# A change to a kernel

A Trainium2 kernel in raw Bass. Each change is traced through the code before it is run; then its result is given, and at the end why.

## The inputs

From the reference program:

~~~python
kernel_name = 'mk_flamingo_gated_d4_seqx_r8_c6f1cf'
~~~

The reference program's inputs, by name, type and shape:

~~~text
x: float32 [4, 256, 128]
ctx_1024: float32 [4, 256, 128]
mask_BxSxS2_bk0: bool [4, 256, 256]
g_xattn: float32 [4]
g_ffn: float32 [4]
L0_xattn_Wq: float32 [128, 128]
L0_xattn_Wk: float32 [128, 128]
L0_xattn_Wv: float32 [128, 128]
L0_xattn_Wo: float32 [128, 128]
L0_ffn_W_Q: float32 [128, 128]
L0_ffn_W_K: float32 [128, 128]
L0_ffn_W_O: float32 [128, 128]
L0_ffn_W_inv: float32 [128, 128]
L0_ffn_V_fwd: float32 [8, 128, 64]
L0_ffn_W_fwd: float32 [8, 128, 64]
L0_ffn_U_fwd: float32 [8, 128, 64]
L0_ffn_b_fwd: float32 [8, 128]
L0_ffn_V_inv: float32 [8, 128, 64]
L0_ffn_W_inv_exp: float32 [8, 128, 64]
L0_ffn_U_inv: float32 [8, 128, 64]
L0_ffn_b_inv: float32 [8, 128]
L0_ffn_router_w1: float32 [128, 128]
L0_ffn_router_b1: float32 [128]
L0_ffn_router_w2: float32 [8, 128]
L0_ffn_router_b2: float32 [8]
L0_ffn_alpha_bi: float32 []
L0_ffn_expert_bias: float32 [8]
L1_xattn_Wq: float32 [1024, 128]
L1_xattn_Wkv: float32 [2048, 128]
L1_xattn_Wo: float32 [128, 1024]
L1_xattn_nbias: float32 [1]
L1_ffn_centroids: float32 [8, 128]
L1_ffn_gamma: float32 [8, 128]
L1_ffn_beta: float32 [8, 128]
L1_ffn_W1: float32 [8, 512, 128]
L1_ffn_b1: float32 [8, 512]
L1_ffn_W2: float32 [8, 128, 512]
L1_ffn_b2: float32 [8, 128]
L2_ffn_kernel: float32 [128, 128]
L2_ffn_bias: float32 [128]
L2_ffn_a: float32 [128, 16]
L2_ffn_b: float32 [16, 128]
L3_xattn_ln_l_w: float32 [128]
L3_xattn_ln_l_b: float32 [128]
L3_xattn_ln_c_w: float32 [128]
L3_xattn_ln_c_b: float32 [128]
L3_xattn_Wq: float32 [128, 1024]
L3_xattn_Wkv: float32 [128, 2048]
L3_xattn_Wo: float32 [1024, 128]
L3_xattn_bo: float32 [128]
L3_ffn_gate_w: float32 [8, 128]
L3_ffn_gate_k: float32 [8, 128, 512]
L3_ffn_up_k: float32 [8, 128, 512]
L3_ffn_down_k: float32 [8, 512, 128]
L3_ffn_sh_gate: float32 [128, 256]
L3_ffn_sh_up: float32 [128, 256]
L3_ffn_sh_down: float32 [256, 128]
~~~

## The kernel

This version passes the check below. Parts that the changes do not touch are left out, as marked.

~~~python
from contextlib import ExitStack
import numpy as np
import concourse.bass as bass
from concourse import mybir
F32 = mybir.dt.float32
F32R = mybir.dt.float32r
U32 = mybir.dt.uint32
I32 = mybir.dt.int32
U8 = mybir.dt.uint8
ALU = mybir.AluOpType
ACT = mybir.ActivationFunctionType
AX = mybir.AxisListType
P = 128
B, S, D = 4, 256, 128
T = B * S
NT = T // P
# ... lines 17 to 20 left out
GH = P // BLK
NG = H // GH
DH8 = D // H
# ... lines 24 to 34 left out
for _name, _width in (
    ("ident", P), ("wv0", P), ("one_rows", 1), ("inv_n", 2 * NT),
    ("iota", E), ("gates", 8), ("nbias", 1), ("alpha", 1), ("rb2", E), ("ebias", E), ("rb1", 1),
# ... lines 38 to 51 left out
SLOTS = 256
TILES = (2 * T + (E - 1) * (SLOTS - 1)) // SLOTS
ROW = 132
FAR = 1 << 20
W_ROUTE = 3 * P + E + TILES
NF = 4
class Order:
    def __init__(self, eng, sem):
        self.eng, self.sem = eng, sem
        self.base, self.i, self.per, self.local = 0, None, 0, 0
    def loop(self, i, per):
        self.i, self.per, self.local = i, per, 0
    def end(self, passes):
        assert self.local == self.per, (self.local, self.per)
        self.base += passes * self.per
        self.i, self.per, self.local = None, 0, 0
    def done(self, ins):
        ins.then_inc(self.sem, 1)
        if self.i is None:
            self.base += 1
        else:
            self.local += 1
        return ins
    def wait(self):
        self.eng.wait_ge(self.sem, self.base if self.i is None else self.i * self.per + (self.base + self.local))
    def step(self, ins):
        self.done(ins)
        self.wait()
# ... lines 80 to 82 left out
        self.sem, self.per, self.passes = sem, per, passes
    def at(self, call, i, k):
        return i * self.per + (call * self.per * self.passes + k + START)
def build(nc, x, ctx_tok, ctx_t, mask, small, wa0, wf0, wb1, wf1, sel, wb3, wf3, spreads, route, blank, out):
    stack = ExitStack()
    with stack:
        def sb(name, shape, dt=F32):
            return stack.enter_context(nc.sbuf_tensor(name, shape, dt))
        def sem(name):
            return stack.enter_context(nc.semaphore(name))
        sm = sb("small_operands", [P, N_SMALL])
        res = sb("residual", [P, NT, D])
        xn = sb("normed_tokens", [P, NT, D])
        xf = sb("normed_t", [P, T])
        xh = sb("normed_t_high", [P, T], F32R)
        xl = sb("normed_t_low", [P, T], F32R)
        out_t = sb("sublayer_out_t", [P, T])
        ctok = sb("context_tokens", [P, NT, D])
        ch = sb("context_t_high", [P, T], F32R)
        cl = sb("context_t_low", [P, T], F32R)
        gate = sb("tanh_gates", [P, 8])
        mask_u8 = sb("mask_bytes", [P, 2 * T], U8)
# ... lines 105 to 114 left out
        raw_a = sb("raw_a", [P, E * W_F1])
# ... lines 116 to 118 left out
        RSEL = (NQ * W_B, CAP + 2 * T)
# ... lines 120 to 158 left out
        s_out = sem("stored")
        s_pcl, s_clear = sem("parts_cleared"), sem("feed_forward_cleared")
        s_res = sem("residual_done")
# ... lines 162 to 166 left out
        def norm_stats(order, t0, z, src):
            for t in range(t0, t0 + 4):
                order.done(nc.vector.bn_stats(stats[:, t, :], src[:, t, :]))
            order.wait()
            for t in range(t0, t0 + 4):
                order.done(nc.vector.bn_aggr(z.mv[:, t, :], stats[:, t, :]))
            order.wait()
# ... lines 174 to 195 left out
        def norm_dve_tokens(dve, order, n, src, dst, meanwhile=None, tail=None, first=0, early=None):
# ... lines 197 to 233 left out
        def norm_act(act, m, f32=True, high=None, w=None, b=None, k=6, done=None):
            for h in range(2):
                act.wait_ge(s_xt, 2 * m + h + 1)
                act.wait_ge(s_xs, 2 * splits(m) if done is None else done)
# ... lines 238 to 244 left out
        def norm_dve_split(dve, order, m, hi, lo, from_bank=True, k=6, between=None):
# ... lines 246 to 267 left out
        def back_half(dve, order, r, n, h, signal=None):
            dve.wait_ge(s_rt, 2 * r + h + 1)
            t = res[:, 4 * h:4 * h + 4, :].rearrange("p t d -> p (t d)")
            ins = nc.vector.scalar_tensor_tensor(out=t, in0=bank(6 + h), scalar=gate[:, n:n + 1], in1=t,
# ... lines 272 to 289 left out
        a_p += [raw_a[:, 6144 + 1024 * k:7168 + 1024 * k] for k in range(2)]
# ... lines 291 to 507 left out
        def small_operands_act(act):
# ... lines 509 to 511 left out
            nc.scalar.activation(a_w[0], raw_a[:, RA0:RA0 + 2 * P], ACT.Copy).then_inc(s_aw, 1)
            nc.scalar.activation(half(ch, 1), half(out_t, 1), ACT.Copy).then_inc(s_ch, 1)
        def small_operands_pool(pool):
            pool.wait_ge(s_aw, 1)
            nc.gpsimd.tensor_tensor(a_w[1], raw_a[:, RA0:RA0 + 2 * P], a_w[0].bitcast(F32), ALU.subtract).then_inc(s_aw, 1)
# ... lines 517 to 519 left out
        def small_act(act, c):
# ... lines 521 to 541 left out
            def sums(x):
                at("pv", 2 * x + 2)
                nc.scalar.activation(half(a_raw, x % 2), bank(4), ACT.Copy).then_inc(A["raw"].sem, 1)
            def weights(x, k):
                u = UNITS[k]
                at("s", 4 * x + k + 1)
                nc.scalar.activation(a_p[u], bank(2 * (u % 2), 2), ACT.Exp,
                                     scale=float(1.0 / np.sqrt(np.float32(DH8)))).then_inc(A["p"].sem, 1)
            def slot(x):
                ahead = x + 2 < STEPS
                if x:
                    sums(x - 1)
# ... lines 554 to 579 left out
            sums(STEPS - 1)
# ... lines 581 to 597 left out
        def small_dve(dve, order, c, queried, asides):
# ... lines 599 to 617 left out
            def normalise(x):
                at("rt", x + 1)
                h = x % 2
                sums = bank(5).rearrange("p (t j c) -> p t j c", t=4, j=GH)
                rec = a_rec[:, 4 * h:4 * h + 4, :]
                order.step(nc.vector.reciprocal(rec, sums[:, :, :, DH8]))
                nc.vector.tensor_tensor(
                    a_att[:, 4 * h:4 * h + 4, (x // 2) * BLK:(x // 2 + 1) * BLK].rearrange("p t (j d) -> p t j d", j=GH),
                    sums[:, :, :, 0:DH8], rec.unsqueeze(3).to_broadcast((P, 4, GH, DH8)), ALU.mult)\
# ... lines 627 to 703 left out
        class Count:
            def __init__(self, name, total):
                self.sem, self.total = sem("w_" + name), total
            def wait(self, eng, c, n):
                if n > 0:
                    eng.wait_ge(self.sem, c * self.total + n)
# ... lines 710 to 720 left out
        w_side = [t[:, a:a + 4096] for t, a in ((raw_b, 8192), (raw_a, 4096))]
        w_rb = [s[:, 0:2048] for s in w_side]
        w_rows = nc.dram_tensor("reciprocal_rows", (2 * 8, S), F32, kind="Internal").ap()
# ... lines 724 to 736 left out
        def wide_first_values_pe(pe, c):
            W["w"].wait(pe, c, 2)
            for n in range(4):
                wide_values(0, n, n)
        def wide_pe(pe, c, m, raw, r0):
            def at(name, n):
                W[name].wait(pe, c, n)
# ... lines 744 to 794 left out
                last.then_inc(W["sp"].sem, 1)
# ... lines 796 to 871 left out
        def wide_first_values_act(act, c):
            for n in range(4):
                W["vp"].wait(act, c, n + 1)
                nc.scalar.activation(w_v[:, 2 * n:2 * n + 2, :].rearrange("p t c -> p (t c)"),
                                     bank(n), ACT.Copy).then_inc(W["va"].sem, 1)
        def wide_act(act, c, func, bias):
            def at(name, n):
                W[name].wait(act, c, n)
# ... lines 880 to 886 left out
            def sums(x):
# ... lines 888 to 901 left out
            def body(i):
                ahead = i < LAST
                for k in range(4):
# ... lines 905 to 907 left out
                    sums(x)
# ... lines 909 to 926 left out
        def wide_pool(pool, c):
            def add(g):
                W["p"].wait(pool, c, g + 1)
                W["dn"].wait(pool, c, g // 2)
# ... lines 931 to 933 left out
            def normalise(i, k):
                W["rb"].wait(pool, c, 32 * (i + 1))
                W["pvc"].wait(pool, c, 4 * i + 4)
# ... lines 937 to 947 left out
        def wide_spread(sp, c, raw, r0):
            for i in range(LAST):
                W["rec"].wait(sp, c, i + 1)
                sp.dma_start(w_rows, w_rec[0:P:DH8, :]).then_inc(W["row"].sem, 16)
                W["row"].wait(sp, c, 16 * (i + 1))
                W["nm"].wait(sp, c, 4 * i)
# ... lines 954 to 956 left out
                if i == 1:
                    W["o"].wait(sp, c, 2)
                    sp.dma_start(raw[:, r0:r0 + 8 * P], spreads).then_inc(s_spread, 16)
                if i == 2 and c == 1:
                    W["o"].wait(sp, c, 4)
                    sp.dma_start(k_route, route).then_inc(s_route, 16)
# ... lines 963 to 967 left out
        def wide_weights_high(dve, c, i, raw, r0):
            qkv = raw[:, i * W_B + r0:i * W_B + r0 + 3 * QW]
            W["qk"].wait(dve, c, 8 * (i - 1))
            nc.vector.tensor_copy(w_w[i % 2][0], qkv).then_inc(W["w"].sem, 1)
        def wide_weights_low(dve, c, i, raw, r0):
            qkv = raw[:, i * W_B + r0:i * W_B + r0 + 3 * QW]
            W["w"].wait(dve, c, 2 * i + 1)
            nc.vector.tensor_tensor(w_w[i % 2][1], qkv, w_w[i % 2][0].bitcast(F32), ALU.subtract).then_inc(W["w"].sem, 1)
        def wide_dve(dve, order, c, raw, r0, between, spare):
            def at(name, n):
                W[name].wait(dve, c, n)
# ... lines 979 to 986 left out
            def bound(g):
# ... lines 988 to 991 left out
                if c == 0:
                    ins = nc.vector.scalar_tensor_tensor(
# ... lines 994 to 1064 left out
        def tokens_in(dve, order, n, src, halves=(0, 1)):
            for h in halves:
                r = res[:, 4 * h:4 * h + 4, :].rearrange("p t d -> p (t d)")
                s = src[:, 4 * h:4 * h + 4, :].rearrange("p t d -> p (t d)")
                order.done(nc.vector.scalar_tensor_tensor(out=r, in0=s, scalar=gate[:, n:n + 1], in1=r,
                                                          op0=ALU.mult, op1=ALU.add))
            order.wait()
# ... lines 1072 to 1075 left out
        def pick_first(order, oh, t1):
            iota = col("iota").unsqueeze(1).to_broadcast((P, NT, E))
            order.step(nc.vector.tensor_scalar(t1, t1, -float(E), None, ALU.mult))
            order.step(nc.vector.tensor_tensor(t1, t1, iota, ALU.add))
# ... lines 1080 to 1084 left out
        def split_stack(order, w, at, last=False):
            hi, lo = stk[:, :, at:at + E], stk[:, :, at + E:at + 2 * E]
            order.step(nc.vector.tensor_copy(hi.bitcast(F32R), w))
            ins = nc.vector.tensor_tensor(lo.bitcast(F32R), w, hi, ALU.subtract)
# ... lines 1089 to 1143 left out
        f_raw = raw_a[:, RF0:RF0 + 2 * NKT * W_F0].rearrange("p (k b c) -> p k b c", k=NKT, b=2)
# ... lines 1145 to 1252 left out
        def f0_scales(dve, order):
            order.done(nc.vector.tensor_scalar(col("inv_n", NT, NT), col("inv_n", NT, NT), col("alpha"), None, ALU.mult))
            order.done(nc.vector.tensor_tensor(rbias, col("rb2"), col("ebias"), ALU.add))
# ... lines 1256 to 1261 left out
        def experts_clear_pool(pool, c, k):
            if k == 0:
                W["qk"].wait(pool, c, 24)
# ... lines 1265 to 1270 left out
        def f0_dve(dve, order):
            dve.wait_ge(s_pcl, 3)
            for b in range(B):
                order.done(nc.vector.tensor_tensor_scan(f_cum[:, b * S:(b + 1) * S], f_ones, xf[:, b * S:(b + 1) * S],
                                                        0.0, ALU.mult, ALU.add))
            order.wait()
# ... lines 1277 to 1346 left out
        def f1_shifts_pe(pe, experts):
            pe.wait_ge(ld["f1"], 16)
            for e in experts:
                for f in range(NF):
                    last = nc.tensor.matmul(ps[:, 5, S + e * NF + f:S + e * NF + f + 1],
                                            raw_a[:, e * W_F1 + f * P:e * W_F1 + (f + 1) * P], col("beta", e, 1),
# ... lines 1353 to 1429 left out
        def f1_piece(dve, i, s, k):
            def expert(base, n):
                return sm[:, bass.ds(i * (2 * n) + (s * n + SMALL[base][0]), n)]
            w1 = raw_a[:, bass.ds(i * (2 * W_F1) + s * W_F1, 512)]
            w2 = raw_a[:, bass.ds(i * (2 * W_F1) + (s * W_F1 + 512), 512)]
# ... lines 1435 to 1439 left out
            elif k == 2:
                dve.wait_ge(G["w"].sem, G["w"].at(0, i, 5 * s + 1))
                ins = nc.vector.scalar_tensor_tensor(out=lo[:, 0:512], in0=w1, scalar=gam,
                                                     in1=hi[:, 0:512].bitcast(F32), op0=ALU.mult, op1=ALU.subtract)
            elif k == 3:
                dve.wait_ge(G["w"].sem, G["w"].at(0, i, 5 * s + 2))
                ins = nc.vector.tensor_tensor(lo[:, 512:1024], w2, hi[:, 512:1024].bitcast(F32), ALU.subtract)
# ... lines 1447 to 1471 left out
            def step(i, n, last_pass=False):
                def at(name, k):
                    dve.wait_ge(G[name].sem, G[name].at(0, i, k))
                s = n // 8
                at("a", n + 1)
                at("dn", n - 3)
                nc.vector.tensor_tensor(g_a[n % 4][1], g_af[n % 4], g_a[n % 4][0].bitcast(F32), ALU.subtract)\
                    .then_inc(G["al"].sem, 1)
                if n % 4 == 1 and n > 1:
                    weigh(dve, i, (n - 5) // 4)
                for k in () if s == 1 and last_pass or n >= 16 else {2: (0, 1), 3: (2,), 4: (3, 4)}.get(n % 8, ()):
                    if k == 0:
                        at("dn", 8 * s)
                        at("cb", s)
                    if s == 0:
                        f1_piece(dve, i, 1, k)
                    else:
                        f1_piece(dve, i + 1, 0, k)
# ... lines 1490 to 1496 left out
                dve.wait_ge(G["dn"].sem, G["dn"].at(0, i, 4 * q + 4))
                dve.wait_ge(G["cc"].sem, G["cc"].at(0, i, s + 1))
                dve.wait_ge(G["acc"].sem, G["acc"].at(0, i, q - 1))
                b2 = sm[:, bass.ds(i * 2 + (s + SMALL["b2"][0]), 1)]
                nc.vector.scalar_tensor_tensor(out=g_t[h], in0=bank(3 + h), scalar=b2, in1=half(g_cw, h),
                                               op0=ALU.add, op1=ALU.mult).then_inc(G["t"].sem, 1)
            step(0, 0)
            step(0, 1)
            routing()
            factors()
            passes(dve, body)
        q_s = [sb(f"quant_{n}", [P, 1]) for n in ("max", "all", "scale", "inverse")]
        q_w = sb("quant_weights", [P, D])
        s_qm, s_qa, s_ql, s_qw = [sem("quant_" + n) for n in ("row_max", "all_max", "low_rank", "ready")]
        def quant_pool(pool):
            pool.wait_ge(s_qm, 1)
            nc.gpsimd.partition_all_reduce(q_s[1][:, :], q_s[0][:, :], P, bass.bass_isa.ReduceOp.max).then_inc(s_qa, 1)
        def quant_pe(pe, k):
            pe.wait_ge(ld["rest"], 16)
            nc.tensor.matmul(ps[:, k, 0:D], col("lora_a"), col("lora_b"), start=True, stop=True).then_inc(s_ql, 1)
        def quant_dve_max(dve):
            nc.vector.tensor_reduce(q_s[0][:, :], col("quant_w"), AX.X, ALU.max, apply_absolute_value=True).then_inc(s_qm, 1)
        def quant_dve(dve, order):
            dve.wait_ge(s_qa, 1)
            dve.wait_ge(s_ql, 1)
            scale, inv, w = q_s[2][:, :], q_s[3][:, :], q_w[:, :]
            order.step(nc.vector.tensor_scalar(scale, q_s[1][:, :], 1.0 / 7.0, None, ALU.mult))
            order.step(nc.vector.reciprocal(inv, scale))
            order.step(nc.vector.tensor_scalar(w, col("quant_w"), inv, None, ALU.mult))
            order.step(nc.vector.tensor_scalar(w, w, ROUND, None, ALU.add))
            order.step(nc.vector.tensor_scalar(w, w, -ROUND, 7.0, ALU.add, ALU.min))
            order.step(nc.vector.tensor_scalar(w, w, -8.0, scale, ALU.max, ALU.mult))
            nc.vector.tensor_tensor(w, w, ps[:, 7, 0:D], ALU.add).then_inc(s_qw, 1)
        DENSE = 12
        UNITS3 = DENSE + 2 * TILES
        K = {n: Count("f3_" + n, t) for n, t in dict(
            w=4, sw=2, gu=UNITS3, sg=UNITS3, a=UNITS3, ah=UNITS3, al=UNITS3, dn=UNITS3, ye=2, yt=2, xt=TILES, xh=TILES,
            xl=TILES, yc=TILES, yk=TILES, ys=TILES).items()}
        s_kh, s_kl, s_hs, s_ls, s_route, s_blank, s_base, s_disp, s_ret = [sem("f3_" + n) for n in (
            "high_split", "low_split", "high_stored", "low_stored", "constants_loaded", "rows_blanked", "base_stored",
            "rows_sent", "rows_added")]
        s_kx, s_oh, s_rank, s_slot, s_eid = [sem("f3_" + n) for n in (
            "rows_staged", "choices_ready", "ranks_product", "slots_ready", "experts_ready")]
        s_wl = [sem(f"f3_tile_weights_{k}") for k in range(3)]
        s_rows = [sem(f"f3_rows_{k}") for k in range(2)]
        k_w = [(wr[:, 3072 * s:3072 * s + 1536], wr[:, 3072 * s + 1536:3072 * s + 3072]) for s in range(2)]
        k_a = [(wr[:, 6144 + 512 * k:6656 + 512 * k], wr[:, 7168 + 512 * k:7680 + 512 * k]) for k in range(2)]
        k_xt = [(wr[:, 8192 + 512 * k:8448 + 512 * k], wr[:, 8448 + 512 * k:8704 + 512 * k]) for k in range(2)]
        k_sg = [wf[:, 512 * k:512 * (k + 1)] for k in range(2)]
        k_af = [wf[:, 1024 + 512 * k:1536 + 512 * k] for k in range(2)]
# ... lines 1547 to 1555 stand in the diff
        k_route = raw_a[:, 1024:1024 + W_ROUTE]
        k_before, k_ones, k_seg = [k_route[:, P * k:P * (k + 1)] for k in range(3)]
        k_per, k_tile_n = k_route[:, 3 * P:3 * P + E], k_route[:, 3 * P + E:]
        def k_temp(a, n):
            return raw_a[:, 1440 + a:1440 + a + n]
        k_run, k_at, k_cmp = k_temp(0, 128), k_temp(128, 128), k_temp(256, TILES * E)
        k_n, k_end, k_first = k_temp(400, E), k_temp(408, E), k_temp(416, E)
        k_slot_f, k_slot = k_temp(424, 2 * NT), k_temp(440, 2 * NT).bitcast(U32)
        k_eid_f, k_eid = k_temp(456, TILES), k_temp(472, TILES).bitcast(I32)
        k_g0 = k_temp(488, NT)
        k_stage = raw_a[:, 2048:2048 + 2 * NT * ROW].rearrange("p (k t c) -> p k t c", k=2, t=NT)
        k_x = [k_stage[:, k, :, 0:D] for k in range(2)]
        k_rows = raw_a[:, 4160:4160 + TILES * 2 * ROW].rearrange("p (j b c) -> p j b c", j=TILES, b=2)
        FULL = [(0, h, f, NF) for h in range(2) for f in range(NF)]
        SHARED = [(1, h, f, 2) for h in range(2) for f in range(2)]
        STEPS3 = FULL + SHARED
        def f3_split_pool(pool):
            pool.wait_ge(ld["f3"], 16)
            for e in range(1, E):
                raw = raw_b[:, e * W_F3:(e + 1) * W_F3]
                if e > 1:
                    pool.wait_ge(s_hs, 16 * (e - 1))
                    pool.wait_ge(s_kl, e - 1)
                nc.gpsimd.tensor_copy(k_high.bitcast(F32R), raw).then_inc(s_kh, 1)
                pool.wait_ge(s_kh, e)
                nc.gpsimd.tensor_tensor(raw.bitcast(F32R), raw, k_high, ALU.subtract).then_inc(s_kl, 1)
        def f3_split_store(sp):
            for e in range(1, E):
                sp.wait_ge(s_kh, e)
                sp.dma_start(k_split[e, :, 0:W_F3], k_high).then_inc(s_hs, 16)
                sp.wait_ge(s_kl, e)
                sp.dma_start(k_split[e, :, W_F3:2 * W_F3], raw_b[:, e * W_F3:(e + 1) * W_F3]).then_inc(s_ls, 16)
        def f3_sync(sp):
            sp.wait_ge(s_disp, 16 * 2 * NT)
# ... lines 1590 to 1601 stand in the diff
                    K["dn"].wait(pool, 0, DENSE + 2 * (j - 3) + 2)
                e = nc.gpsimd.value_load(k_eid[0:1, j:j + 1], min_val=1, max_val=E - 1)
                nc.gpsimd.dma_start(k_wf[j % 3], k_split[bass.ds(e, 1), :, :].rearrange("e p c -> (e p) c").bitcast(F32R))\
# ... lines 1605 to 1620 stand in the diff
            pool.wait_ge(s_slot, 1)
            for k in range(2):
                for t in range(NT):
                    nc.gpsimd.indirect_dma_start(
                        k_disp, bass.IndirectOffsetOnAxis(ap=k_slot[:, k * NT + t:k * NT + t + 1], axis=0), k_stage[:, k, t, :], None,
                        bounds_check=TILES * SLOTS - 1, oob_is_err=False).then_inc(s_disp, 16)
            pool.wait_ge(s_hs, 16 * (E - 1))
            pool.wait_ge(s_ls, 16 * (E - 1))
# ... lines 1629 to 1635 stand in the diff
                if j:
                    back(j - 1)
            back(TILES - 1)
        def f3_pe(pe, m):
            logits_pe(xf, col("gate_w"), 5, ready=2 * m + 1)
            pe.wait_ge(s_xs, 2 * splits(m) + 2)
            def at(name, n):
                K[name].wait(pe, 0, n)
            def up(n):
                s, h, f, nf = STEPS3[n]
                if n == 0:
                    at("w", 4)
                elif n == len(FULL):
                    at("sw", 2)
                at("a", n - 1)
                for k in range(2):
                    c0 = (k * nf + f) * P
                    last = mm3(bank(2 * k + n % 2), [v[:, c0:c0 + P] for v in k_w[s]], (half(xh, h), half(xl, h)))
                last.then_inc(K["gu"].sem, 1)
            def down(n):
                s, h, f, nf = STEPS3[n]
                at("al", n + 1)
                c0 = (2 * nf + f) * P
                if s == 0:
                    last = mm3(bank(4 + h), [v[:, c0:c0 + P] for v in k_w[0]], k_a[n % 2], start=f == 0, stop=f == nf - 1)
                else:
                    for t in range(4):
                        tile = slice(t * P, (t + 1) * P)
                        last = mm3(ps[:, 6 + h, tile], [v[:, tile] for v in k_a[n % 2]], [v[:, c0:c0 + P] for v in k_w[1]],
                                   start=f == 0 and t == 0, stop=f == nf - 1 and t == 3)
                last.then_inc(K["dn"].sem, 1)
            def ranks():
                pe.wait_ge(s_oh, 1)
                pe.wait_ge(s_route, 16)
                for i, w in enumerate((k_before, k_ones)):
# ... lines 1671 to 1691 left out
            def rows_in(j):
                if j in (0, 2):
                    pe.wait_ge(s_rows[j // 2], 16)
                if j == 0:
                    pe.wait_ge(s_res, 2)
                at("xl", j - 1)
                for b in range(2):
                    last = nc.tensor.transpose(ps[:, 5 + j % 2, b * P:(b + 1) * P], k_rows[:, j, b, 0:D], ident)
                last.then_inc(K["xt"].sem, 1)
            def tile_up(n):
# ... lines 1702 to 1706 left out
                for k in range(2):
                    for c in range(2):
                        c0 = (NF * k + 2 * u + c) * P
                        last = mm3(ps[:, 2 * k + n % 2, c * SLOTS:(c + 1) * SLOTS],
                                   [k_wf[j % 3][:, a + c0:a + c0 + P] for a in (0, W_F3)], k_xt[j % 2])
                last.then_inc(K["gu"].sem, 1)
            def tile_down(n):
# ... lines 1714 to 1717 left out
                for c in range(2):
                    c0 = (2 * NF + 2 * u + c) * P
                    last = mm3(ps[:, 4, 0:SLOTS], [k_wf[j % 3][:, a + c0:a + c0 + P] for a in (0, W_F3)],
                               [v[:, c * SLOTS:(c + 1) * SLOTS] for v in k_a[n % 2]], start=u == 0 and c == 0, stop=u == 1 and c == 1)
# ... lines 1722 to 1732 left out
            for j in range(TILES):
                ahead = j + 1 < TILES
                if j + 2 < TILES:
# ... lines 1736 to 1744 left out
            rows_back(TILES - 1)
        def f3_act(act):
            softmax_act(act, 2)
            def at(name, n):
                K[name].wait(act, 0, n)
# ... lines 1750 to 1760 left out
            def rows_high(j):
                at("xt", j + 1)
                at("gu", DENSE + 2 * (j - 1))
                nc.scalar.activation(k_xt[j % 2][0], ps[:, 5 + j % 2, 0:SLOTS], ACT.Copy).then_inc(K["xh"].sem, 1)
            def rows_sum(j):
                at("dn", DENSE + 2 * j + 2)
                at("yk", j - 1)
                nc.scalar.activation(k_yt[j % 2], ps[:, 4, 0:SLOTS], ACT.Copy).then_inc(K["yc"].sem, 1)
            for n in range(UNITS3):
# ... lines 1770 to 1778 left out
                if n > DENSE and n % 2:
# ... lines 1780 to 1782 left out
                    if j + 2 < TILES:
                        rows_high(j + 2)
            high(UNITS3 - 1)
            rows_sum(TILES - 1)
        def f3_piece(dve, k):
# ... lines 1788 to 1792 left out
            else:
                K["w"].wait(dve, 0, k - 1)
                ins = nc.vector.tensor_tensor(lo[:, c], w[:, c], hi[:, c].bitcast(F32), ALU.subtract)
# ... lines 1796 to 1800 left out
        def f3_dve(dve, order):
            def at(name, n):
                K[name].wait(dve, 0, n)
            def shared_weights(k):
# ... lines 1805 to 1808 left out
                else:
                    at("sw", 1)
                    ins = nc.vector.tensor_tensor(lo, w, hi.bitcast(F32), ALU.subtract)
                ins.then_inc(K["sw"].sem, 1)
            def weight(k):
                order.done(nc.vector.tensor_scalar(k_stage[:, k, :, D], mcol, gate[:, 7:8], None, ALU.mult))
# ... lines 1815 to 1819 left out
            def slots():
                dve.wait_ge(s_route, 16)
# ... lines 1822 to 1826 left out
                order.done(nc.vector.tensor_tensor(k_n, by_expert(k_run)[:, :, 2 * NT - 1], k_per, ALU.mult))
                order.step(nc.vector.tensor_tensor(k_at, k_run, total, ALU.subtract))
                order.done(nc.vector.tensor_scalar(k_n, k_n, (SLOTS - 1) / (2.0 * SLOTS), ROUND, ALU.add, ALU.add))
# ... lines 1830 to 1833 left out
                order.step(nc.vector.scalar_tensor_tensor(out=by_expert(k_at), in0=k_first.unsqueeze(2).to_broadcast((P, E, 2 * NT)),
                                                          scalar=float(SLOTS), in1=by_expert(k_at), op0=ALU.mult, op1=ALU.add))
                at_k = k_at.rearrange("p (e k t) -> p k t e", e=E, k=2)
                for k, choice in enumerate((oh, oh2)):
                    order.done(nc.vector.tensor_tensor(at_k[:, k], at_k[:, k], choice, ALU.mult))
                order.wait()
# ... lines 1840 to 1842 left out
                for k, choice in enumerate((oh, oh2)):
                    ins = nc.vector.scalar_tensor_tensor(out=slot[:, k], in0=choice[:, :, 0], scalar=float(FAR), in1=slot_f[:, k],
                                                         op0=ALU.mult, op1=ALU.add)
                    if k:
                        order.wait()
                        ins.then_inc(s_slot, 1)
                    else:
                        order.done(ins)
            def tiles_experts():
                cmp = k_cmp.rearrange("p (j e) -> p j e", j=TILES)
                order.step(nc.vector.tensor_tensor(cmp, k_tile_n.unsqueeze(2).to_broadcast((P, TILES, E)),
                                                   k_end.unsqueeze(1).to_broadcast((P, TILES, E)), ALU.is_ge))
                order.step(nc.vector.tensor_reduce(k_eid_f, cmp, AX.X, ALU.add))
                nc.vector.tensor_scalar(k_eid, k_eid_f, float(E - 1), None, ALU.min).then_inc(s_eid, 1)
            def expert_factor():
                order.step(nc.vector.tensor_tensor(k_g0, oh[:, :, 0], oh2[:, :, 0], ALU.add))
                order.step(nc.vector.scalar_tensor_tensor(out=k_g0, in0=k_g0, scalar=gate[:, 7:8], in1=ex[:, :, 0],
                                                          op0=ALU.mult, op1=ALU.mult))
            def expert_in(h):
                at("yt", h + 1)
                for t in range(4 * h, 4 * h + 4):
                    order.done(nc.vector.scalar_tensor_tensor(out=res[:, t, :], in0=ps[:, 4 + h, (t % 4) * P:(t % 4 + 1) * P],
                                                              scalar=k_g0[:, t:t + 1], in1=res[:, t, :], op0=ALU.mult, op1=ALU.add))
            def shared_in(h):
                at("dn", len(FULL) + 2 * (h + 1))
                order.wait()
                t = res[:, 4 * h:4 * h + 4, :].rearrange("p t d -> p (t d)")
                nc.vector.scalar_tensor_tensor(out=t, in0=bank(6 + h), scalar=gate[:, 7:8], in1=t, op0=ALU.mult, op1=ALU.add)\
                    .then_inc(s_res, 1)
            def low(n):
                at("ah", n + 1)
                at("dn", n - 1)
                nc.vector.tensor_tensor(k_a[n % 2][1], k_af[n % 2], k_a[n % 2][0].bitcast(F32), ALU.subtract)\
                    .then_inc(K["al"].sem, 1)
            def step(n):
                at("sg", n + 1)
                at("al", n - 1)
                at("ah", n - 1)
                nc.vector.tensor_tensor(k_af[n % 2], k_sg[n % 2], bank(2 + n % 2), ALU.mult).then_inc(K["a"].sem, 1)
                if n and n != DENSE:
                    low(n - 1)
            def rows_low(j):
                at("xh", j + 1)
                nc.vector.tensor_tensor(k_xt[j % 2][1], ps[:, 5 + j % 2, 0:SLOTS], k_xt[j % 2][0].bitcast(F32), ALU.subtract)\
                    .then_inc(K["xl"].sem, 1)
            def rows_weigh(j):
                at("yk", j + 1)
                if j > 1:
                    dve.wait_ge(s_ret, 32 * (j - 1))
                nc.vector.tensor_tensor(k_ytok[j % 2], ps[:, 7, 0:SLOTS].rearrange("p (b d) -> p b d", b=2),
                                        k_rows[:, j, :, D:D + 1].to_broadcast((P, 2, D)), ALU.mult).then_inc(K["ys"].sem, 1)
            dve.wait_ge(s_lg, 4)
            order.step(nc.vector.tensor_copy(lg, ps[:, 5, 0:NT * E].rearrange("p (t e) -> p t e", t=NT)))
            softmax_dve(dve, order, 2)
            pick_equal(order, ex, t1, mcol)
            weight(0)
            pick_first(order, oh, t1)
            step(0)
            second_equal()
            weight(1)
            step(1)
            pick_first(order, oh2, t1)
            order.wait()
            nc.vector.tensor_copy(k_g0, mcol).then_inc(s_oh, 1)
            step(2)
            slots()
            step(3)
            tiles_experts()
            expert_factor()
            shared_weights(0)
            step(4)
            shared_weights(1)
            for n in range(5, DENSE):
                step(n)
                if n == 7:
                    expert_in(0)
            low(DENSE - 1)
            expert_in(1)
            for h in range(2):
                shared_in(h)
            rows_low(0)
            rows_low(1)
            for n in range(DENSE, UNITS3):
                step(n)
                j = (n - DENSE) // 2
                if n % 2 and j + 2 < TILES:
                    rows_low(j + 2)
                elif n % 2 == 0 and j > 1:
                    rows_weigh(j - 2)
# ... lines 1932 to 1937 stand in the diff
            flat_cap = raw_b[:, CAP:CAP + 2 * T]
            order.step(nc.vector.tensor_scalar(flat_cap, mask_u8[:, :], -BIG, BIG, ALU.mult, ALU.add))
        def mask_floor(dve, order):
            flat_cap = raw_b[:, CAP:CAP + 2 * T]
            order.step(nc.vector.tensor_scalar(flat_cap, flat_cap, w_floor, None, ALU.add))
        block = stack.enter_context(nc.Block())
        def start(eng, *uses):
            for use, names in uses:
                for name in names.split():
                    eng.sem_inc(use[name].sem, START)
        @block.sync
        def _(sp):
            def load(dst, src, name):
                sp.dma_start(dst, src).then_inc(ld[name], 16)
            load(res[:, 0:4, :], x[:, 0:4, :], "x")
            load(res[:, 4:8, :], x[:, 4:8, :], "x1")
            load(sm[:, 0:N_FIRST], small[:, 0:N_FIRST], "small")
            load(out_t[:, :], ctx_t, "ctx_t")
            load(raw_a[:, RA0:RA0 + 2 * P], wa0, "a0")
            sp.dma_start(raw_b[:, RSEL[0]:RSEL[0] + 1024], sel[:, 0:1024]).then_inc(ld["sel"], 16)
            sp.dma_start(raw_b[:, RSEL[1]:RSEL[1] + 1024], sel[:, 1024:2048]).then_inc(ld["sel"], 16)
            load(sm[:, N_FIRST:N_SMALL], small[:, N_FIRST:N_SMALL], "rest")
            load(raw_a[:, RF0:RF0 + 2 * NKT * W_F0], wf0, "f0")
            load(mask_u8[:, :], mask, "mask")
# ... lines 1962 to 1968 stand in the diff
            wide_spread(sp, 0, raw_b, RB1)
            sp.wait_ge(G["w"].sem, G["w"].at(0, PASSES, 0))
            load(raw_a[:, RB3:RB3 + NQ * W_B], wb3, "b3")
            W["acc"].wait(sp, 0, 2 * NQ)
            sp.wait_ge(s_sel, 4)
            load(raw_b[:, :], wf3, "f3")
# ... lines 1975 to 1981 stand in the diff
            nc.gpsimd.memset(mhalf[:, :], -0.5).then_inc(s_init, 1)
            pool.wait_ge(s_init, 1)
            norm_pool(pool, 0)
            small_operands_pool(pool)
            small_pool(pool, 0)
            quant_pool(pool)
            f0_clear_pool(pool)
            norm_pool(pool, 1)
            context_pool(pool)
            norm_pool(pool, 2)
            wide_pool(pool, 0)
            norm_pool(pool, 3)
            pool.wait_ge(s_clear, 1)
            f1_pool(pool)
            small_pool(pool, 1)
            norm_pool(pool, 4)
            f3_split_pool(pool)
            norm_pool(pool, 5)
            norm_pool(pool, 6)
            wide_pool(pool, 1)
            norm_pool(pool, 7)
            f3_pool(pool)
        @block.scalar
        def _(act):
            start(act, (A, "y v p raw"), (F, "xs"), (G, "a cc"))
            act.wait_ge(ld["small"], 16)
            nc.scalar.activation(gate[:, :], col("gates"), ACT.Tanh).then_inc(s_gate, 1)
            small_operands_act(act)
            norm_act(act, 0, f32=False, high=xh)
            small_project_act(act)
            small_act(act, 0)
            f0_compose_act(act)
            norm_act(act, 1, high=xh)
            f0_act(act)
            wide_first_values_act(act, 0)
# ... lines 2017 to 2026 left out
            norm_act(act, 6, k=4, done=2 * splits(5))
# ... lines 2028 to 2033 left out
        def _(dve):
            order = Order(dve, s_dve)
            start(dve, (A, "red m2 yf att"), (F, "w z"), (G, "w al t"))
            norm_dve_tokens(dve, order, 0, res, xn, None, lambda h: dve.wait_ge(ld[("x", "x1")[h]], 16))
# ... lines 2038 to 2050 left out
            norm_sums(dve, order, 1, 0, res)
            norm_dve_tokens(dve, order, 1, res, xn, None, lambda h: back_half(dve, order, 0, 0, h), 1)
            norm_dve_split(dve, order, 1, xh, xl)
            f0_dve(dve, order)
            norm_dve_tokens(dve, order, 2, res, xn, None, lambda h: back_half(dve, order, 1, 1, h))
            norm_dve_split(dve, order, 2, xh, xl, k=4)
            def wide_half(c, n, h):
                W["acc"].wait(dve, c, 2 * LAST + h + 1)
                tokens_in(dve, order, n, xn, (h,))
            def wide_first(c, n, k):
                wide_half(c, n, 0)
                norm_sums(dve, order, k, 0, res)
            wide_dve(dve, order, 0, raw_b, RB1, lambda: wide_first(0, 2, 3), lambda k: f1_first(dve, k))
            norm_dve_tokens(dve, order, 3, res, xn, None, lambda h: wide_half(0, 2, h), 1, lambda: f1_shifts_dve(dve))
# ... lines 2065 to 2070 left out
            norm_dve_tokens(dve, order, 4, res, xn, None, lambda h: back_half(dve, order, 2, 3, h))
            norm_dve_split(dve, order, 4, xh, xl, k=4)
            def second_weights():
                dve.wait_ge(A["yp"].sem, A["yp"].at(1, NG, 0))
                wide_weights(dve, 1, 0, raw_a, RB3, ld["b3"])
            def first_att():
                dve.wait_ge(A["att"].sem, A["att"].at(1, NG, -1))
                tokens_in(dve, order, 4, a_att, (0,))
                norm_sums(dve, order, 5, 0, res)
# ... lines 2080 to 2083 left out
            norm_dve_tokens(dve, order, 5, res, xn, None, last_att, 1)
            def quantised(h):
                dve.wait_ge(s_rt, 2 * 3 + h + 1)
                r = xn[:, 4 * h:4 * h + 4, :]
                order.step(nc.vector.tensor_tensor(r, bank(6 + h).rearrange("p (t d) -> p t d", t=4),
                                                   col("quant_bias").unsqueeze(1).to_broadcast((P, 4, D)), ALU.add))
                tokens_in(dve, order, 5, xn, (h,))
            for h in range(2):
                context_low(dve, 5, h)
                quantised(h)
                norm_sums(dve, order, 6, h, res)
            for h in range(2):
                norm_tiles(dve, order, 6, h, res, xn)
            norm_dve_split(dve, order, 7, xh, xl, False)
            order.step(nc.vector.tensor_copy(xn[:, :, :], col("bo").unsqueeze(1).to_broadcast((P, NT, D))))
            wide_dve(dve, order, 1, raw_a, RB3, lambda: wide_first(1, 6, 7), lambda k: f3_first(dve, k))
            norm_dve_tokens(dve, order, 7, res, k_x[0], None, lambda h: wide_half(1, 6, h), 1)
# ... lines 2101 to 2103 left out
        def _(pe):
# ... lines 2105 to 2112 left out
            wide_first_values_pe(pe, 0)
            norm_pe(pe, 2, 2, k=4)
            wide_pe(pe, 0, 2, raw_b, RB1)
            norm_pe(pe, 3, 3)
            f1_pe(pe, 3)
            norm_pe(pe, 4, 4, k=4)
            small_pe(pe, 1, 4)
            context_pe(pe)
            norm_pe(pe, 5, 6, k=4)
            pe.wait_ge(s_qw, 1)
            tokens_pe(pe, xf, q_w[:, :], ((s_xf, 2 * 6 + 1), (s_xf, 2 * 6 + 2)))
            pe.wait_ge(s_xs, 2 * splits(5) + 2)
            wide_first_values_pe(pe, 1)
            norm_pe(pe, 6, 7, k=4)
            wide_pe(pe, 1, 7, raw_a, RB3)
            norm_pe(pe, 7, 8, k_x[0])
            f3_pe(pe, 8)
def tokens_first(a):
    return np.ascontiguousarray(a.reshape(NT, P, D).transpose(1, 0, 2))
def selectors():
    a = np.zeros((P, 2, NG, 2, P), np.float32)
    for k, reps in enumerate((((0, 1), (2,)), ((0, 2), (1,)))):
        for low in range(2):
            for rep in reps[low]:
                for h in range(H):
                    for d in range(DH8):
                        a[h * DH8 + d, k, h // GH, low, BLK * (h % GH) + DH8 * rep + d] = 1
    return a.reshape(P, 4 * NG * P)
def route_constants():
    a = np.zeros((P, W_ROUTE), np.float32)
    a[:, 0:P] = np.triu(np.ones((P, P), np.float32), 1)
    a[:, P:2 * P] = 1
    a[:, 2 * P:3 * P] = np.arange(P) % 16 != 0
    a[:, 3 * P + 1:3 * P + E] = 1 / SLOTS
    a[:, 3 * P + E:] = np.arange(TILES)
# ... lines 2148 to 2154 stand in the diff
    from concourse.bass_utils import run_bass_kernel_spmd as _run
    arrays = layout({k: np.asarray(v) for k, v in inputs.items()})
    nc = _bacc.Bacc("TRN2", target_bir_lowering=False, num_devices=1)
    aps = {n: nc.dram_tensor("in_" + n, a.shape, mybir.dt.from_np(a.dtype), kind="ExternalInput").ap()
           for n, a in arrays.items()}
    out = nc.dram_tensor("out_tokens", (P, NT, D), F32, kind="ExternalOutput").ap()
    build(nc, out=out, **aps)
    r = _run(nc, [{"in_" + n: a for n, a in arrays.items()}], core_ids=[0])
    got = np.asarray(r.results[0]["out_tokens"])
    return np.ascontiguousarray(got.transpose(1, 0, 2)).reshape(B, S, D)
def layout(v):
    f = np.float32
    sm = np.zeros((P, N_SMALL), f)
    def put(name, a, rows=slice(None)):
        at, width = SMALL[name]
        sm[rows, at:at + width] = a
    r = np.arange(P)
    put("ident", np.eye(P, dtype=f))
    spreads = np.concatenate([r[:, None] == BLK * (2 * (r[None, :] // DH) + b) + DH8 * k for k in range(4) for b in range(2)],
                             1).astype(f)
    d = np.zeros((4, BLK), f)
    for k in range(4):
        d[k, DH8 * k:DH8 * (k + 1)] = 1
    put("den_ones", d.reshape(1, 4 * BLK))
    put("one_rows", ((r % BLK == 24) | (r % BLK == 25)).astype(f)[:, None])
    put("inv_n", np.tile(np.stack([f(1) / (r + 1).astype(f), f(1) / (P + r + 1).astype(f)], 1), (1, NT)))
    put("iota", np.arange(E, dtype=f)[None, :])
    put("gates", np.stack([v["g_xattn"], v["g_ffn"]], 1).reshape(1, 8))
    put("nbias", v["L1_xattn_nbias"].reshape(1, 1))
    put("alpha", v["L0_ffn_alpha_bi"].reshape(1, 1))
    put("rb2", v["L0_ffn_router_b2"][None, :])
    put("ebias", v["L0_ffn_expert_bias"][None, :])
    put("rb1", v["L0_ffn_router_b1"][:, None])
    put("gamma", v["L1_ffn_gamma"].T)
    put("beta", v["L1_ffn_beta"].T)
    put("b1", v["L1_ffn_b1"].reshape(E, NF, P).transpose(2, 0, 1).reshape(P, E * NF))
    put("b2", v["L1_ffn_b2"].T)
# ... lines 2192 to 2195 left out
    put("centroids", v["L1_ffn_centroids"].T)
    put("gate_w", v["L3_ffn_gate_w"].T)
    put("router_w2", v["L0_ffn_router_w2"].T)
# ... lines 2199 to 2202 left out
    for n in ("W_inv", "W_O", "router_w1"):
        put(n, v["L0_ffn_" + n].T)
    put("wv0", v["L0_xattn_Wv"].T)
    put("wo0", v["L0_xattn_Wo"].T)
    put("quant_w", v["L2_ffn_kernel"])
    put("lora_a", v["L2_ffn_a"].T, slice(0, 16))
    put("lora_b", v["L2_ffn_b"], slice(0, 16))
    e = np.arange(E)
    sel_e = ((r[:, None] % E == e[None, :]) & (r[:, None] < 2 * E)).astype(f)
    put("sel_e", np.repeat(sel_e, P, axis=1))
    wf0 = np.zeros((P, NKT, 2, W_F0), f)
    for br, (nv, nw, nu) in enumerate((("V_fwd", "W_fwd", "U_fwd"), ("W_inv_exp", "V_inv", "U_inv"))):
        for k in range(NKT):
            two = slice(2 * k, 2 * k + 2)
            wf0[:, k, br, 0:P] = v["L0_ffn_" + nv][two].transpose(1, 0, 2).reshape(D, P)
            wf0[:, k, br, P:2 * P] = v["L0_ffn_" + nw][two].transpose(1, 0, 2).reshape(D, P)
            wf0[:, k, br, 2 * P:3 * P] = v["L0_ffn_" + nu][two].transpose(0, 2, 1).reshape(P, D)
            expert = 2 * k + r[None, :] // 64
            wf0[:, k, br, 3 * P:] = ((r[:, None] // (2 * E) == br) & (r[:, None] % E == expert)).astype(f)
    def wide(wq_t, wk_t, wv_t, wo):
        a = np.zeros((P, NQ, W_B), f)
        for q in range(NQ):
            s = slice(q * QW, (q + 1) * QW)
            a[:, q, 0:QW], a[:, q, QW:2 * QW], a[:, q, 2 * QW:3 * QW] = wq_t[:, s], wk_t[:, s], wv_t[:, s]
            a[:, q, 3 * QW:] = wo[s, :].reshape(2, P, D).transpose(1, 0, 2).reshape(P, 2 * D)
# ... lines 2228 to 2230 left out
    wf1 = np.zeros((P, E, W_F1), f)
    wf1[:, :, :512] = v["L1_ffn_W1"].transpose(2, 0, 1)
    wf1[:, :, 512:] = v["L1_ffn_W2"].reshape(E, D, NF, P).transpose(3, 0, 2, 1).reshape(P, E, NF * D)
    wf3 = np.zeros((P, E * W_F3 + W_SH), f)
# ... lines 2235 to 2237 left out
    a[:, :, 1024:] = v["L3_ffn_down_k"].reshape(E, NF, P, D).transpose(2, 0, 1, 3).reshape(P, E, NF * D)
# ... lines 2239 to 2241 left out
    sh[:, 512:] = v["L3_ffn_sh_down"].reshape(2, P, D).transpose(1, 0, 2).reshape(P, 2 * D)
    c = v["ctx_1024"]
    arrays = dict(
        x=tokens_first(v["x"]), ctx_tok=tokens_first(c), ctx_t=np.ascontiguousarray(c.reshape(T, D).T),
        mask=np.ascontiguousarray(v["mask_BxSxS2_bk0"].reshape(B, S, 2, P).transpose(3, 0, 2, 1)).reshape(P, 2 * T),
        small=sm,
        wa0=np.concatenate([v["L0_xattn_Wq"].T, v["L0_xattn_Wk"].T], 1),
        sel=selectors(),
        wf0=wf0.reshape(P, 2 * NKT * W_F0),
        wb1=wide(v["L1_xattn_Wq"].T, kv1[:w].T, kv1[w:].T, v["L1_xattn_Wo"].T),
# ... lines 2252 to 2256 left out
        blank=blank_rows(),
    )
    return arrays
~~~

## The check

Each version is built for the chip and then run in the instruction-level simulator with its race detector on. The run must end, and the outputs must be finite and agree with the reference within bounds. A version can fail by a data race, a semaphore race, a deadlock, NaN or inf, wrong values, a read of memory that it has not written, or a refusal by the build. The simulator fills memory that was never written with NaN and refuses most reads of bytes that still belong to an earlier tile.

## Change 1, to the kernel above

~~~diff
--- before.py
+++ after.py
@@ -1547,9 +1547,12 @@
         k_t = [wf[:, 3072 + 512 * k:3584 + 512 * k] for k in range(2)]
         k_split = nc.dram_tensor("split_experts", (E, P, 2 * W_F3), F32, kind="Internal").ap()
         k_disp = nc.dram_tensor("sent_rows", (TILES * SLOTS, ROW), F32, kind="Internal").ap()
-        k_acc = nc.dram_tensor("sums", (T + SLOTS, D), F32, kind="Internal").ap()
+        k_acc = nc.dram_tensor("pair_rows", (2 * T + SLOTS, D), F32, kind="Internal").ap()
         k_high = raw_a[:, 4096:4096 + W_F3]
         k_wf = [tile_w[:, 2 * W_F3 * k:2 * W_F3 * (k + 1)] for k in range(3)]
+        s_pair = [sem(f"f3_pairs_loaded_{h}") for h in range(2)]
+        s_fin = sem("f3_half_done")
+        k_pair = [raw_a[:, 2048 + 1024 * h:3072 + 1024 * h].rearrange("p (k t d) -> p k t d", k=2, t=4) for h in range(2)]
         k_wt = [raw_b[:, W_F3 * (1 + 2 * k):W_F3 * (3 + 2 * k)] for k in range(3)]
         k_ytok = [raw_a[:, 256 * k:256 * (k + 1)].rearrange("p (b d) -> p b d", b=2) for k in range(2)]
         k_yt = [raw_a[:, 512 + 256 * k:768 + 256 * k] for k in range(2)]
@@ -1590,12 +1593,14 @@
             for k, (a, b) in enumerate(((0, 2), (2, TILES))):
                 sp.dma_start(k_rows[:, a:b].rearrange("p j b c -> p j (b c)"),
                              k_disp[a * SLOTS:b * SLOTS, :].rearrange("(j p b) c -> p j (b c)", p=P, b=2)).then_inc(s_rows[k], 16)
+            sp.wait_ge(s_ret, 32 * TILES)
+            pairs = k_acc[0:2 * T, :].rearrange("(k p t) d -> p k t d", k=2, t=NT)
             for h in range(2):
-                sp.wait_ge(s_res, h + 1)
-                sp.dma_start(k_acc[0:T, :].rearrange("(p t) d -> p t d", t=NT)[:, 4 * h:4 * h + 4, :],
-                             res[:, 4 * h:4 * h + 4, :]).then_inc(s_base, 16)
-            sp.wait_ge(s_ret, 32 * TILES)
-            sp.dma_start(out.rearrange("p t d -> p (t d)"), k_acc[0:T, :].rearrange("(p t) d -> p (t d)", t=NT)).then_inc(s_out, 16)
+                for k in range(2):
+                    sp.dma_start(k_pair[h][:, k], pairs[:, k, 4 * h:4 * h + 4, :]).then_inc(s_pair[h], 16)
+            for h in range(2):
+                sp.wait_ge(s_fin, h + 1)
+                sp.dma_start(out[:, 4 * h:4 * h + 4, :], res[:, 4 * h:4 * h + 4, :]).then_inc(s_out, 16)
         def f3_pool(pool):
             def weights(j):
                 if j >= 3:
@@ -1605,16 +1610,14 @@
                     .then_inc(s_wl[j % 3], 16)
             def back(j):
                 K["ys"].wait(pool, 0, j + 1)
-                if j:
-                    pool.wait_ge(s_ret, 32 * j)
                 for b in range(2):
                     nc.gpsimd.indirect_dma_start(
                         k_acc, bass.IndirectOffsetOnAxis(ap=k_rows[:, j, b, D + 1:D + 2].bitcast(U32), axis=0), k_ytok[j % 2][:, b, :],
-                        None, bounds_check=T + SLOTS - 1, oob_is_err=True, compute_op=ALU.add).then_inc(s_ret, 16)
+                        None, bounds_check=2 * T + SLOTS - 1, oob_is_err=True).then_inc(s_ret, 16)
             pool.wait_ge(s_xn, NT * 8)
             nc.gpsimd.tensor_copy(k_x[1], k_x[0]).then_inc(s_kx, 1)
             for k in range(2):
-                nc.gpsimd.iota(k_stage[:, k, :, D + 1:D + 2].rearrange("p t c -> p (t c)").bitcast(U32), [[1, NT]], base=0,
+                nc.gpsimd.iota(k_stage[:, k, :, D + 1:D + 2].rearrange("p t c -> p (t c)").bitcast(U32), [[1, NT]], base=k * T,
                                channel_multiplier=NT).then_inc(s_kx, 1)
             pool.wait_ge(s_kx, 3)
             pool.wait_ge(s_blank, 16)
@@ -1629,7 +1632,7 @@
             pool.wait_ge(s_eid, 1)
             for j in range(3):
                 weights(j)
-            pool.wait_ge(s_base, 48)
+            pool.wait_ge(s_base, 32)
             for j in range(TILES):
                 if j + 3 < TILES:
                     weights(j + 3)
@@ -1932,6 +1935,16 @@
             low(UNITS3 - 1)
             rows_weigh(TILES - 2)
             rows_weigh(TILES - 1)
+            for h in range(2):
+                dve.wait_ge(s_pair[h], 32)
+                for k in range(2):
+                    t = res[:, 4 * h:4 * h + 4, :]
+                    ins = nc.vector.tensor_tensor(t, t, k_pair[h][:, k], ALU.add)
+                    if k:
+                        order.wait()
+                        ins.then_inc(s_fin, 1)
+                    else:
+                        order.done(ins)
         def mask_cap(dve, order):
             dve.wait_ge(ld["mask"], 16)
             order.step(nc.vector.tensor_scalar(w_floor, col("nbias"), -8.0, None, ALU.mult))
@@ -1962,7 +1975,9 @@
             load(raw_b[:, RB1:RB1 + NQ * W_B], wb1, "b1")
             load(ctok[:, :, :], ctx_tok, "ctx_tok")
             sp.dma_start(k_disp.rearrange("(p s) c -> p (s c)", p=P), blank).then_inc(s_blank, 16)
-            sp.dma_start(k_acc[T:T + SLOTS, :].rearrange("(p s) c -> p (s c)", p=P), blank[:, 0:2 * D]).then_inc(s_base, 16)
+            for k in range(2):
+                sp.dma_start(k_acc[k * T:(k + 1) * T, :].rearrange("(p s) c -> p s c", p=P),
+                             blank.rearrange("p (s c) -> p s c", c=ROW)[:, 0:NT, 0:D]).then_inc(s_base, 16)
             sp.wait_ge(s_aw, 2)
             sp.wait_ge(F["u"].sem, F["u"].at(0, NKT, 0))
             load(raw_a[:, :], wf1, "f1")
@@ -1975,7 +1990,7 @@
             f3_split_store(sp)
             wide_spread(sp, 1, raw_a, RB3)
             f3_sync(sp)
-            sp.wait_ge(s_out, 16)
+            sp.wait_ge(s_out, 32)
         @block.gpsimd
         def _(pool):
             start(pool, (G, "acc"))
@@ -2148,7 +2163,7 @@
     return a
 def blank_rows():
     a = np.zeros((TILES * SLOTS, ROW), np.float32)
-    a[:, D + 1] = (T + np.arange(TILES * SLOTS) % SLOTS).astype(np.uint32).view(np.float32)
+    a[:, D + 1] = (2 * T + np.arange(TILES * SLOTS) % SLOTS).astype(np.uint32).view(np.float32)
     return a.reshape(P, 2 * TILES * ROW)
 def kernel(**inputs):
     import concourse.bacc as _bacc
~~~

### Trace

1. The hunks, in the diff's order.
 - `k_acc` grows to `(2 * T + SLOTS, D)`. New are `s_pair[2]`, `s_fin` and `k_pair`, which covers raw_a columns 2048 to 4096.
 - `f3_sync` drops the store of `res` into `k_acc`. It waits `s_ret` for `32 * TILES`, loads four pair blocks, waits `s_fin` and stores `res` to `out`.
 - `back(j)` loses `pool.wait_ge(s_ret, 32 * j)` and the `compute_op` add. Its bound becomes `2 * T + SLOTS - 1`.
 - The iota base becomes `k * T`.
 - The `s_base` wait goes from 48 to 32.
 - DVE gains two adds per half into `res`.
 - SP zeroes rows 0 to 2T of `k_acc` in two DMAs.
 - The final `s_out` wait becomes 32.
 - Blank ids start at `2 * T`.

2. Shapes and ids. T = 1024, P = 128, NT = 8. TILES = (2048 + 7·255)//256 = 3833//256 = 14 if E is 8, as the eight-way strides suggest. `k_acc` has 2304 rows. The iota gives k·1024 + 8p + t, and `"(k p t) d -> p k t d"` reads row k·1024 + 8p + t, so the two agree. Blank ids run 2048 to 2303 and the bound is 2303. Indices are in range.

3. Do pair rows that are never sent hold defined bytes? Choices on expert 0 get `FAR` added and are dropped under `oob_is_err=False`. Their `k_acc` rows keep the zero fill. That fill reads `blank` viewed as 28 rows of 132 columns, `[:, 0:NT, 0:D]`. Only column D + 1 = 129 is nonzero, so columns 0 to 127 are zero. Each DMA adds 16, which makes 32, and the pool waits for 32 before `back(0)`. Rows from 2048 up are not filled, and `pairs = k_acc[0:2 * T, :]` does not read them. Closed by that slice.

4. `k_pair` space. `k_stage` is raw_a 2048 to 2048 + 2·8·132 = 4160; `k_rows` begins at 4160; `k_ytok` and `k_yt` lie below 1024; k_temp lies from 1440 to about 1952. `k_pair[1]` ends at 4096. The last printed readers of `k_stage` are the dispatch scatters, and `f3_sync` opens with `sp.wait_ge(s_disp, 16 * 2 * NT)`, the full total. The loads overwrite nothing live there.

5. The pair loads: `s_ret` at 32·14 = 448 is the total of 28 scatters of 16 each, so it cannot be met early. `s_pair[h]` gets two DMAs and the DVE waits for 32, again a total. `s_out` gets two stores and waits for 32. All totals close.

6. The removed wait in `back`. Before, `pool.wait_ge(s_ret, 32 * j)` let tile j go out only after tiles 0 to j−1 had landed, so one tile was in flight. Now the only wait left in `back` is `K["ys"].wait(pool, 0, j + 1)`. The `ys` increment of tile j comes from `rows_weigh(j)`, which for j > 1 waits `dve.wait_ge(s_ret, 32 * (j - 1))` to protect the `k_ytok[j % 2]` slot read by tile j−2.

7. Is that DVE wait still exact?
 - j = 0: no wait; `ys` = 1; `back(0)` issues two scatters, 32 increments to come.
 - j = 1: no wait; `ys` = 2; `back(1)` issues two more with no wait on the first two. Up to 64 increments are now outstanding.
 - j = 2: the DVE waits `s_ret >= 32`, meant as "tile 0 landed". Increments of tile 1 count as well. For example, 20 from tile 0 and 12 from tile 1 meet it while part of tile 0 is still being read out of `k_ytok[0]`.
 - A middle trip, j = 7: the wait is 192, for tiles 0 to 5. Tile 6 was issued after `ys` = 7, whose wait of 160 covers at best tiles 0 to 4. Tiles 5 and 6 share the count.
 - Last, j = 13: the wait is 384, with tiles 11 and 12 both in flight.

 The Trainium skill's DMA page describes exactly this: two in-flight DMAs sharing one semaphore let early engine completions of the later one fill the count. It also says that the same queue does not order completion. No other printed line orders `back(j-1)` behind the landing of `back(j-2)`. The suspicion stands, and it holds on every schedule because it lies in the ordering, not in the timing.

8. The same removal touches DRAM writes. Unfilled slots carry 2048 + slot % 256, so two tiles with unfilled slots at the same offset write the same dump row. Trailing unused tiles are all blank, and tiles 12 and 13 would both write 2048 to 2303. `back(13)` does not wait for `back(12)`. Overlapping unordered writes are likely, though harmless to values because those rows are never read.

9. The new DVE tail. For k = 0, `res` gets `t + k_pair[h][:, 0]` with `order.done(ins)`. For k = 1 the `tensor_tensor(t, t, ...)` line runs first, and `order.wait()` is placed after it. So the second add reads `t` with no wait on the first add's write. The skill's VectorE page says the drain does not make a same-engine read-after-write safe. `slots()` uses the same arrangement, but there k = 0 and k = 1 write different slices, so no read depends on it. This is a second ordering fault, at the very end of the run.

10. The `res` bytes before that tail: `shared_in` signals `s_res`, and PE's `rows_in(0)` waits for `s_res` 2 before the `xt` chain that returns to the DVE. The stores wait `s_fin` h + 1, carried by the k = 1 add. Those orders hold. Removing the `s_base` increments of the old `res` store matches the new count of 32.

11. Weighing. Indices, zero fill, space and totals hold, and the arithmetic should match the reference if all orders are kept. Three faults remain: the `s_ret` wait in `rows_weigh`, met by either of two tiles from j = 2; the dump-row overlap; and the unwaited read of `res` in the final adds. The `s_ret` fault comes first in the run and does not depend on data. The expected first failure is a semaphore race on `s_ret`, with a data race as the nearest alternative.

Verdict before the run: it fails with a semaphore race (chance of passing: 7 in 100).

### Result

The version failed with a semaphore race.

~~~text
SemaphoreRace: DVE (I-4637) waits for semaphore $241 f3_rows_added >= 32, which can be met by Pool (I-694) (incremented it to 16), Pool (I-697) (incremented it to 32) and also by Pool (I-716) (incremented it to 48), Pool (I-719) (incremented it to 64): on hardware the wait may pass after either.
~~~

## Trying a fix

Step 7 found this: I-4637 is `rows_weigh(2)`, waiting `s_ret` >= 32; Pool I-694 and I-697 belong to tile 0, I-716 and I-719 to tile 1. Counts need splitting by `j % 2`, the `k_ytok` slot. Steps 8 and 9 name two more faults, also mended.

~~~diff
--- before.py
+++ after.py
@@ -1533,7 +1533,7 @@
             w=4, sw=2, gu=UNITS3, sg=UNITS3, a=UNITS3, ah=UNITS3, al=UNITS3, dn=UNITS3, ye=2, yt=2, xt=TILES, xh=TILES,
             xl=TILES, yc=TILES, yk=TILES, ys=TILES).items()}
-        s_kh, s_kl, s_hs, s_ls, s_route, s_blank, s_base, s_disp, s_ret = [sem("f3_" + n) for n in (
+        s_kh, s_kl, s_hs, s_ls, s_route, s_blank, s_base, s_disp = [sem("f3_" + n) for n in (
             "high_split", "low_split", "high_stored", "low_stored", "constants_loaded", "rows_blanked", "base_stored",
-            "rows_sent", "rows_added")]
+            "rows_sent")]
         s_kx, s_oh, s_rank, s_slot, s_eid = [sem("f3_" + n) for n in (
             "rows_staged", "choices_ready", "ranks_product", "slots_ready", "experts_ready")]
@@ -1548,8 +1548,8 @@
         k_split = nc.dram_tensor("split_experts", (E, P, 2 * W_F3), F32, kind="Internal").ap()
         k_disp = nc.dram_tensor("sent_rows", (TILES * SLOTS, ROW), F32, kind="Internal").ap()
-        k_acc = nc.dram_tensor("pair_rows", (2 * T + SLOTS, D), F32, kind="Internal").ap()
+        k_acc = nc.dram_tensor("pair_rows", (2 * T + TILES * SLOTS, D), F32, kind="Internal").ap()
         k_high = raw_a[:, 4096:4096 + W_F3]
         k_wf = [tile_w[:, 2 * W_F3 * k:2 * W_F3 * (k + 1)] for k in range(3)]
-        s_pair = [sem(f"f3_pairs_loaded_{h}") for h in range(2)]
+        s_ret = [sem(f"f3_rows_added_{k}") for k in range(2)]
         s_fin = sem("f3_half_done")
         k_pair = [raw_a[:, 2048 + 1024 * h:3072 + 1024 * h].rearrange("p (k t d) -> p k t d", k=2, t=4) for h in range(2)]
@@ -1594,9 +1594,10 @@
                 sp.dma_start(k_rows[:, a:b].rearrange("p j b c -> p j (b c)"),
                              k_disp[a * SLOTS:b * SLOTS, :].rearrange("(j p b) c -> p j (b c)", p=P, b=2)).then_inc(s_rows[k], 16)
-            sp.wait_ge(s_ret, 32 * TILES)
+            for k in range(2):
+                sp.wait_ge(s_ret[k], 32 * ((TILES + 1 - k) // 2))
             pairs = k_acc[0:2 * T, :].rearrange("(k p t) d -> p k t d", k=2, t=NT)
             for h in range(2):
                 for k in range(2):
-                    sp.dma_start(k_pair[h][:, k], pairs[:, k, 4 * h:4 * h + 4, :]).then_inc(s_pair[h], 16)
+                    sp.dma_start(k_pair[h][:, k], pairs[:, k, 4 * h:4 * h + 4, :]).then_inc(s_rows[h], 16)
             for h in range(2):
                 sp.wait_ge(s_fin, h + 1)
@@ -1614,5 +1615,5 @@
                     nc.gpsimd.indirect_dma_start(
                         k_acc, bass.IndirectOffsetOnAxis(ap=k_rows[:, j, b, D + 1:D + 2].bitcast(U32), axis=0), k_ytok[j % 2][:, b, :],
-                        None, bounds_check=2 * T + SLOTS - 1, oob_is_err=True).then_inc(s_ret, 16)
+                        None, bounds_check=2 * T + TILES * SLOTS - 1, oob_is_err=True).then_inc(s_ret[j % 2], 16)
             pool.wait_ge(s_xn, NT * 8)
             nc.gpsimd.tensor_copy(k_x[1], k_x[0]).then_inc(s_kx, 1)
@@ -1892,5 +1893,5 @@
                 at("yk", j + 1)
                 if j > 1:
-                    dve.wait_ge(s_ret, 32 * (j - 1))
+                    dve.wait_ge(s_ret[j % 2], 32 * (j // 2))
                 nc.vector.tensor_tensor(k_ytok[j % 2], ps[:, 7, 0:SLOTS].rearrange("p (b d) -> p b d", b=2),
                                         k_rows[:, j, :, D:D + 1].to_broadcast((P, 2, D)), ALU.mult).then_inc(K["ys"].sem, 1)
@@ -1937,13 +1938,12 @@
             rows_weigh(TILES - 1)
             for h in range(2):
-                dve.wait_ge(s_pair[h], 32)
+                dve.wait_ge(s_rows[h], 48)
                 for k in range(2):
                     t = res[:, 4 * h:4 * h + 4, :]
                     ins = nc.vector.tensor_tensor(t, t, k_pair[h][:, k], ALU.add)
                     if k:
-                        order.wait()
                         ins.then_inc(s_fin, 1)
                     else:
-                        order.done(ins)
+                        order.step(ins)
         def mask_cap(dve, order):
             dve.wait_ge(ld["mask"], 16)
@@ -2164,5 +2164,5 @@
 def blank_rows():
     a = np.zeros((TILES * SLOTS, ROW), np.float32)
-    a[:, D + 1] = (2 * T + np.arange(TILES * SLOTS) % SLOTS).astype(np.uint32).view(np.float32)
+    a[:, D + 1] = (2 * T + np.arange(TILES * SLOTS)).astype(np.uint32).view(np.float32)
     return a.reshape(P, 2 * TILES * ROW)
 def kernel(**inputs):
~~~

Each slot's wait now counts every earlier scatter of its parity, and tile j is issued after it. Blank slots get distinct rows; the second add waits for the first. Pair loads reuse `s_rows`: 16 plus 32 makes 48, ordered after PE's waits, so the patch declares one semaphore fewer. The remaining risks are a left-out use of `s_ret`, the larger DRAM tensor, or a hidden race on reused columns; a pass is likely. Chance of passing: 85 in 100.

The patched version passed the check.

The run confirms the patch as a whole; the patched version was not run on a chip. It cures the fault: the parity counts are full totals, and tiles j−1 and j may still overlap. The distinct dump rows and the wait between the final adds were not tested alone, so neither is proven needed. The price is `k_acc` at 5632 rows instead of 2304. No printed place is left to mend.

## Why change 1 failed

A wait for at least a count is sound when every increment it did not count comes after the wait, or after the increments it did count. The message applies this rule, and the Trainium skill's DMA page gives its ground in the engines' separate completions. Before the change, the deleted `pool.wait_ge(s_ret, 32 * j)` protected the DVE's count. A chip could overwrite `k_ytok[0]` during the scatter and send wrong rows (not run).

The trace in hindsight. The forecast of a semaphore race on `s_ret` was right. Steps 6 and 7 decided it.

Two details are false. Step 4 has k_temp reaching "about 1952"; `k_g0` ends at 1440 + 488 + 8 = 1936. Step 10 says that removing the old store's increments "matches the new count of 32"; that leaves 48 − 32 = 16, and the 32 comes from the two new zero fills.

TILES = 14 in step 2 rests on E = 8, whose line is left out. The faults of steps 8 and 9 were not reported in the failing run. The patched version mends both in the same patch, so its pass does not show whether the check would have reported either.

To carry over. When a change removes an issuer's wait between DMAs that share one semaphore, recheck every partial-count wait on it: each increment that the wait does not count must be ordered after the wait, or after the increments that it counts.
